# A change to a kernel

A Trainium2 kernel in raw Bass. Each change is traced through the code before it is run; then its result is given, and at the end why.

## The inputs

From the reference program:

~~~python
kernel_name = 'mk_conv_preact_d1_conv_nchw128_6e3da5'
_drawn_inputs = setup_inputs
def setup_inputs(seed: int = 0):
    np.random.seed(seed)
    _w = jnp.asarray
    def _rec_inputs():
        import jax
        import jax.numpy as jnp
        _gk = jax.random.key(seed)
        x = 7.22e-05 + 1 * jax.random.normal(jax.random.fold_in(_gk, 1), (16, 128, 64, 64), jnp.float32)
        return x
    x = _rec_inputs()
    def _L0_conv_setup():
        import jax, jax.numpy as jnp
        import numpy as np
        from jax import lax
        HIDDEN = 128
        def skew(x):
            B, C, H, W = x.shape
            Ws = W + H - 1
            rows = jnp.arange(H)[:, None]
            cols = jnp.arange(Ws)[None, :]
            src = cols - rows
            valid = (src >= 0) & (src < W)
            idx = jnp.clip(src, 0, W - 1)[None, None]
            g = jnp.take_along_axis(x, jnp.broadcast_to(idx, (B, C, H, Ws)), axis=3)
            return jnp.where(valid[None, None], g, jnp.zeros((), x.dtype))
        def unskew(y, W):
            B, C, H, Ws = y.shape
            idx = (jnp.arange(W)[None, :] + jnp.arange(H)[:, None])[None, None]
            return jnp.take_along_axis(y, jnp.broadcast_to(idx, (B, C, H, W)), axis=3)
        key = jax.random.key(seed)
        k1, k2, k3 = jax.random.split(key, 3)
        C = HIDDEN
        x = jax.random.normal(k1, (16, C, 64, 64), dtype=jnp.float32)
        w_is = jax.random.normal(k2, (4 * C, C), dtype=jnp.float32) * (1.0 / np.sqrt(C))
        b_is = jnp.zeros((4 * C,), dtype=jnp.float32)
        w_ss = jax.random.normal(k3, (4 * C, C, 2), dtype=jnp.float32) * (1.0 / np.sqrt(2 * C))
        b_ss = jnp.zeros((4 * C,), dtype=jnp.float32)
        return {'x': x, 'w_is': w_is, 'b_is': b_is, 'w_ss': w_ss, 'b_ss': b_ss}
    _L0_conv_all = _L0_conv_setup()
    _L0_conv_in = {k: v for k, v in _L0_conv_all.items() if k in ('w_is', 'b_is', 'w_ss', 'b_ss', )}
    del _L0_conv_all
    return {
        "x": x,
        "L0_conv_w_is": _L0_conv_in["w_is"],
        "L0_conv_b_is": _L0_conv_in["b_is"],
        "L0_conv_w_ss": _L0_conv_in["w_ss"],
        "L0_conv_b_ss": _L0_conv_in["b_ss"],
    }
def setup_inputs(seed=0):
    import zlib
    import numpy as np
    out = dict(_drawn_inputs(seed))
    spreads = {'L0_conv_b_is': (0.0, 0.1), 'L0_conv_b_ss': (0.0, 0.1)}
    factors = {}
    for name, (base, spread) in spreads.items():
        noise = np.random.default_rng([zlib.crc32(name.encode()), seed]).standard_normal(out[name].shape)
        drawn = base * np.exp(spread * noise) if base else spread * noise
        out[name] = jnp.asarray(drawn.astype(out[name].dtype))
    for name, factor in factors.items():
        out[name] = (out[name] * factor).astype(out[name].dtype)
    return out
~~~

## The kernel

This version passes the check below.

~~~python
from contextlib import ExitStack
import concourse.bass as bass
from concourse import mybir
P = 128
C = 128
H = W = 64
NB = 16
CH = 2
B = NB // CH
G = 4
Q = 4
STEPS = H + W - 1
GROUP = 4
GN_EPS = 1e-5
SUB = 512
PIECES = 4
STAGES = 3
XBUF = 3
HBUF = 2
F32 = mybir.dt.float32
F16 = mybir.dt.float16
I32 = mybir.dt.int32
ALU = mybir.AluOpType
ACT = mybir.ActivationFunctionType
AX_X = mybir.AxisListType.X
def plan_blocks():
    blocks, t = [], 0
    while t < STEPS:
        n = Q if t else Q - 1
        lo = max(0, t - (W - 1))
        hi = min(t + n, H - 1)
        blocks.append((t, n, lo, hi - lo + 1))
        t += n
    return blocks
BLOCKS = plan_blocks()
NBLK = len(BLOCKS)
CHUNKS = H * W // SUB
def diagonal(t):
    lo = max(0, t - (W - 1))
    return lo, min(t + 2, H) - lo
def row_enters(t):
    return t + 1 < STEPS and sum(diagonal(t + 1)) > sum(diagonal(t))
def run(start, step):
    for k, (_, n, _, _) in enumerate(BLOCKS):
        for i in range(n):
            for c in range(CH):
                if k == 0 and i == 0:
                    start(c)
                step(c, k, i)
def has_left(k):
    t0, n, lo, rows = BLOCKS[k]
    return t0 + n == lo + rows - 1
def share(k, i):
    each = -(-B // (BLOCKS[k][1] - 1))
    first = min(i * each, B)
    return first, min(each, B - first)
def prepares(k, i):
    return k + 1 < NBLK and i < BLOCKS[k][1] - 1
def normalised_last(c, k, i):
    other, j = (0, i) if c else (1, i - 1)
    return [(other, j)] if j >= 0 and prepares(k, j) else []
def shares_done(k, i):
    return 1 + sum(BLOCKS[j][1] - 1 for j in range(k)) + min(i + 1, BLOCKS[k][1] - 1)
OFFSET = [0]
for _t, _n, _lo, _rows in BLOCKS:
    OFFSET.append(OFFSET[-1] + _n * B * _rows)
TOTAL = OFFSET[-1]
MAXBLK = Q * B * H
def diagonal_lstm_program(nc, x, x_diag, w_all, b_is, b_ss, ident16, group_mean, out_diag):
    with ExitStack() as ctx:
        def sb(name, shape, dt):
            return ctx.enter_context(nc.sbuf_tensor(name, shape, dt))
        def sem(name):
            return ctx.enter_context(nc.semaphore(name))
        banks = [[ctx.enter_context(nc.psum_tensor(f"gate_{c}_{g}", [P, 512], F32)) for g in range(G)]
                 for c in range(CH)]
        w_nat = sb("w_nat", [P, G, 3, C], F32)
        w_split = sb("w_split", [P, 2, G, 3, C], F16)
        w_t = sb("w_t", [P, 2, G, 3, C], F16)
        ident = sb("ident", [P, P], F16)
        gmean = sb("gmean", [P, P], F32)
        bias_in = sb("bias_in", [P, 2, G], F32)
        bias = sb("bias", [P, G], F32)
        row_max = sb("row_max", [P, G], F32)
        row_exp = sb("row_exp", [P, G], I32)
        up = sb("up", [P, G], F32)
        down = sb("down", [P, G], F32)
        stage = sb("stage", [P, STAGES, H * W], F32)
        stats = sb("stats", [P, 2, CHUNKS, 6], F32)
        mask = sb("mask", [P, Q, Q], F32)
        half = sb("half", [P, B], F32)
        moments = sb("moments", [P, NB, 2], F32)
        dev = sb("dev", [P, 4, NB], F32)
        mean = sb("mean", [P, NB], F32)
        rstd = sb("rstd", [P, NB], F32)
        x_raw = sb("x_raw", [P, CH, XBUF, MAXBLK], F32)
        x_norm = sb("x_norm", [P, CH, MAXBLK], F32)
        x_hi = sb("x_hi", [P, CH, HBUF, MAXBLK], F16)
        x_lo = sb("x_lo", [P, CH, HBUF, MAXBLK], F16)
        h_hi = sb("h_hi", [P, CH, B, H + 1], F16)
        h_lo = sb("h_lo", [P, CH, B, H + 1], F16)
        cell = sb("cell", [P, CH, B, H], F32)
        h_out = sb("h_out", [P, CH, MAXBLK], F32)
        act_f = sb("act_f", [P, CH, B * H], F32)
        act_i = sb("act_i", [P, CH, B * H], F32)
        act_g = sb("act_g", [P, CH, B * H], F32)
        act_o = sb("act_o", [P, CH, B * H], F32)
        tanh_c = act_i
        s_consts = sem("consts_loaded")
        s_weights = sem("weights_loaded")
        s_stage = [[sem(f"stage_loaded_{j}_{part}") for part in range(PIECES)] for j in range(STAGES)]
        s_stage_read = sem("stage_chunks_read")
        s_mask = sem("mask_set")
        s_setup = sem("vector_setup_done")
        s_wsplit = sem("weights_split")
        s_wtrans = sem("weights_transposed")
        s_wready = sem("weights_ready")
        s_moments = sem("moments_of_image_ready")
        s_gm_in = sem("moments_ready")
        s_gm_out = sem("group_moments_ready")
        s_var = sem("variance_ready")
        s_rstd = sem("rstd_ready")
        s_init = sem("state_zeroed")
        s_x = [[sem(f"x_loaded_{c}_{j}") for j in range(XBUF)] for c in range(CH)]
        s_store = [[sem(f"out_stored_{c}_{j}") for j in range(XBUF)] for c in range(CH)]
        s_norm = [sem(f"x_normalised_{c}") for c in range(CH)]
        s_xhi = [sem(f"x_hi_ready_{c}") for c in range(CH)]
        s_xlo = [sem(f"x_lo_ready_{c}") for c in range(CH)]
        s_left = [sem(f"x_left_cleared_{c}") for c in range(CH)]
        s_pre = [[sem(f"gate_sum_{g}_{c}") for g in "figo"] for c in range(CH)]
        s_act = [[sem(f"gate_{g}_{c}") for g in "figo"] for c in range(CH)]
        s_fc = [sem(f"fc_ig_{c}") for c in range(CH)]
        s_c = [sem(f"cell_ready_{c}") for c in range(CH)]
        s_tc = [sem(f"tanh_cell_{c}") for c in range(CH)]
        s_h = [sem(f"h_ready_{c}") for c in range(CH)]
        s_hhi = [sem(f"h_hi_ready_{c}") for c in range(CH)]
        s_hlo = [sem(f"h_lo_ready_{c}") for c in range(CH)]
        s_new = [sem(f"new_rows_set_{c}") for c in range(CH)]
        s_out = [sem(f"out_added_{c}") for c in range(CH)]
        def block_ap(buf, k):
            _, n, _, rows = BLOCKS[k]
            return buf[:, 0:n * B * rows].rearrange("p (s b r) -> p s b r", s=n, b=B)
        def step_rows(buf, k, i):
            t0, _, first, _ = BLOCKS[k]
            lo, rows = diagonal(t0 + i)
            return block_ap(buf, k)[:, i, :, lo - first:lo - first + rows]
        def by_image(buf, rows):
            return buf[:, 0:B * rows].rearrange("p (b r) -> p b r", b=B)
        block = ctx.enter_context(nc.Block())
        @block.sync
        def _(sp):
            def load_image(m):
                if m >= STAGES:
                    sp.wait_ge(s_stage_read, CHUNKS * (m - STAGES + 1))
                for part in range(PIECES):
                    cols = slice(part * (H * W // PIECES), (part + 1) * (H * W // PIECES))
                    sp.dma_start(stage[:, m % STAGES, cols], x[m, :, cols]).then_inc(s_stage[m % STAGES][part], 16)
            def load(c, k):
                n = OFFSET[k + 1] - OFFSET[k]
                j = k % XBUF
                if k >= XBUF:
                    sp.wait_ge(s_store[c][j], 16 * (k // XBUF))
                sp.dma_start(x_raw[:, c, j, 0:n], x_diag[c, :, OFFSET[k]:OFFSET[k + 1]]).then_inc(s_x[c][j], 16)
            def store(c, k):
                t0, n, _, _ = BLOCKS[k]
                sp.wait_ge(s_out[c], t0 + n)
                size = OFFSET[k + 1] - OFFSET[k]
                sp.dma_start(out_diag[c, :, OFFSET[k]:OFFSET[k + 1]],
                             x_raw[:, c, k % XBUF, 0:size]).then_inc(s_store[c][k % XBUF], 16)
            load_image(0)
            sp.dma_start(w_nat[:], w_all).then_inc(s_weights, 16)
            sp.dma_start(bias_in[:, 0, :], b_is).then_inc(s_weights, 16)
            sp.dma_start(bias_in[:, 1, :], b_ss).then_inc(s_weights, 16)
            sp.dma_start(ident[:], ident16).then_inc(s_consts, 16)
            sp.dma_start(gmean[:], group_mean).then_inc(s_consts, 16)
            for m in range(1, NB):
                load_image(m)
                if m == B:
                    load(0, 0)
                    load(0, 1)
                    load(1, 0)
            load(1, 1)
            for c in range(CH):
                for k in range(2, XBUF):
                    load(c, k)
            for k in range(1, NBLK):
                for c in range(CH):
                    store(c, k - 1)
                    if k + XBUF - 1 < NBLK:
                        load(c, k + XBUF - 1)
            for c in range(CH):
                store(c, NBLK - 1)
            for c in range(CH):
                for j in range(XBUF):
                    sp.wait_ge(s_store[c][j], 16 * len(range(j, NBLK, XBUF)))
        @block.vector
        def _(dve):
            done = [0]
            def link(ins):
                done[0] += 1
                ins.then_inc(s_setup, 1)
                dve.wait_ge(s_setup, done[0])
            def chunk_stats(n):
                m, part = divmod(n, CHUNKS)
                piece = CHUNKS // PIECES
                if part % piece == 0:
                    dve.wait_ge(s_stage[m % STAGES][part // piece], 16 * (m // STAGES + 1))
                if part == 0 and m >= 2:
                    dve.wait_ge(s_moments, m - 1)
                nc.vector.bn_stats(stats[:, m % 2, part, :],
                                   stage[:, m % STAGES, part * SUB:(part + 1) * SUB]).then_inc(s_stage_read, 1)
            def image_moments(m):
                dve.wait_ge(s_stage_read, CHUNKS * (m + 1))
                nc.vector.bn_aggr(moments[:, m, :], stats[:, m % 2].rearrange("p n k -> p (n k)")).then_inc(s_moments, 1)
            def image_stats(first, end):
                for m in range(first, end):
                    for part in range(CHUNKS):
                        chunk_stats(m * CHUNKS + part)
                        if part == 0 and m > first:
                            image_moments(m - 1)
                image_moments(end - 1)
            def group_stats(c):
                own = slice(c * B, (c + 1) * B)
                deviation, variance, power, temp, centre, scale = (
                    buf[:, own] for buf in (dev[:, 0], dev[:, 1], dev[:, 2], dev[:, 3], mean, rstd))
                dve.wait_ge(s_gm_out, 2 * c + 1)
                nc.vector.tensor_copy(centre, banks[c][3][:, 0:B])
                link(nc.vector.tensor_tensor(deviation, moments[:, own, 0], banks[c][3][:, 0:B], ALU.subtract))
                link(nc.vector.tensor_tensor(deviation, deviation, deviation, ALU.mult))
                nc.vector.tensor_tensor(deviation, deviation, moments[:, own, 1], ALU.add).then_inc(s_gm_in, 1)
                dve.wait_ge(s_gm_out, 2 * c + 2)
                nc.vector.tensor_scalar(variance, banks[c][3][:, B:2 * B], GN_EPS, None, ALU.add).then_inc(s_var, 1)
                dve.wait_ge(s_rstd, c + 1)
                link(nc.vector.tensor_tensor(temp, power, power, ALU.mult))
                link(nc.vector.tensor_tensor(temp, temp, variance, ALU.mult))
                link(nc.vector.tensor_scalar(temp, temp, -0.5, 1.5, ALU.mult, ALU.add))
                link(nc.vector.tensor_tensor(scale, power, temp, ALU.mult))
            image_stats(0, 1)
            dve.wait_ge(s_weights, 48)
            nc.vector.tensor_tensor(bias[:], bias_in[:, 0, :], bias_in[:, 1, :], ALU.add)
            link(nc.vector.tensor_reduce(row_max[:], w_nat[:].rearrange("p g s i -> p g (s i)"), AX_X, ALU.max,
                                         apply_absolute_value=True))
            link(nc.vector.tensor_scalar(row_max[:], row_max[:], 2.0 ** -110, None, ALU.max))
            link(nc.vector.tensor_scalar(row_exp[:], row_max[:].bitcast(I32), 0x7F800000, None, ALU.bitwise_and))
            link(nc.vector.tensor_scalar(up[:].bitcast(I32), row_exp[:], -1.0, float(267 << 23), ALU.mult, ALU.add))
            link(nc.vector.tensor_scalar(down[:].bitcast(I32), row_exp[:], float(13 << 23), None, ALU.subtract))
            for g in range(G):
                last = nc.vector.tensor_scalar(w_split[:, 0, g].rearrange("p s i -> p (s i)"),
                                               w_nat[:, g].rearrange("p s i -> p (s i)"),
                                               up[:, g:g + 1], None, ALU.mult)
            link(last)
            for g in range(G):
                flat = w_nat[:, g].rearrange("p s i -> p (s i)")
                last = nc.vector.tensor_scalar(flat, flat, up[:, g:g + 1], None, ALU.mult)
            link(last)
            last = nc.vector.tensor_tensor(w_split[:, 1].rearrange("p g s i -> p (g s i)"),
                                           w_nat[:].rearrange("p g s i -> p (g s i)"),
                                           w_split[:, 0].rearrange("p g s i -> p (g s i)"), ALU.subtract)
            last.then_inc(s_wsplit, 1)
            image_stats(1, 2)
            wt = w_t[:].rearrange("p l g s i -> p (l g s i)")
            dve.wait_ge(s_wtrans, 1)
            for n in range(3):
                last = nc.vector.tensor_copy(wt[:, 1024 * n:1024 * n + 1024], banks[0][n][:].bitcast(F16))
            last.then_inc(s_wready, 1)
            def normalise(c, k, first, count):
                src = block_ap(x_raw[:, c, k % XBUF], k)
                dst = block_ap(x_norm[:, c], k)
                for b in range(first, first + count):
                    m = c * B + b
                    last = nc.vector.tensor_scalar(dst[:, :, b, :], src[:, :, b, :], mean[:, m:m + 1],
                                                   rstd[:, m:m + 1], ALU.subtract, ALU.mult)
                last.then_inc(s_norm[c], 1)
            def block_arrived(c, k):
                dve.wait_ge(s_x[c][k % XBUF], 16 * (k // XBUF + 1))
                if k > 0:
                    dve.wait_ge(s_xlo[c], shares_done(k - 2, BLOCKS[k - 2][1]) if k > 1 else 1)
            def cell_update(c, t):
                lo, rows = diagonal(t)
                cols = B * rows
                cc = cell[:, c, :, lo:lo + rows]
                if t > 0 and row_enters(t - 1):
                    dve.wait_ge(s_new[c], t)
                dve.wait_ge(s_act[c][0], t + 1)
                nc.vector.tensor_tensor(by_image(act_f[:, c], rows), by_image(act_f[:, c], rows), cc, ALU.mult)
                dve.wait_ge(s_act[c][2], t + 1)
                nc.vector.tensor_tensor(act_g[:, c, 0:cols], act_g[:, c, 0:cols], act_i[:, c, 0:cols],
                                        ALU.mult).then_inc(s_fc[c], 1)
                dve.wait_ge(s_fc[c], t + 1)
                nc.vector.tensor_tensor(cc, by_image(act_f[:, c], rows), by_image(act_g[:, c], rows),
                                        ALU.add).then_inc(s_c[c], 1)
            def hidden(c, k, i):
                t = BLOCKS[k][0] + i
                lo, rows = diagonal(t)
                left = slice(rows - 1, rows)
                h = by_image(h_out[:, c, i * B * H:(i + 1) * B * H], rows)
                hi, low = (buf[:, c, :, lo + 1:lo + 1 + rows] for buf in (h_hi, h_lo))
                o, tanh = by_image(act_o[:, c], rows), by_image(tanh_c[:, c], rows)
                if k > 0:
                    dve.wait_ge(s_out[c], BLOCKS[k - 1][0] + min(i + 1, BLOCKS[k - 1][1]))
                dve.wait_ge(s_tc[c], t + 1)
                last = nc.vector.tensor_tensor(hi, o, tanh, ALU.mult)
                if row_enters(t):
                    last = nc.vector.tensor_tensor(h_hi[:, c, :, rows + 1:rows + 2], o[:, :, left], tanh[:, :, left], ALU.mult)
                last.then_inc(s_hhi[c], 1)
                nc.vector.tensor_tensor(h, o, tanh, ALU.mult).then_inc(s_h[c], 1)
                if row_enters(t):
                    dve.wait_ge(s_c[c], t + 1)
                    nc.vector.tensor_scalar(cell[:, c, :, rows:rows + 1], cell[:, c, :, left], 1.0, None,
                                            ALU.mult).then_inc(s_new[c], 1)
                dve.wait_ge(s_h[c], t + 1)
                last = nc.vector.tensor_tensor(low, h, hi, ALU.subtract)
                if row_enters(t):
                    last = nc.vector.tensor_tensor(h_lo[:, c, :, rows + 1:rows + 2], h[:, :, left], hi[:, :, left], ALU.subtract)
                last.then_inc(s_hlo[c], 1)
            def step(c, k, i):
                cell_update(c, BLOCKS[k][0] + i)
                if prepares(k, i):
                    if i == 0:
                        block_arrived(c, k + 1)
                    normalise(c, k + 1, *share(k, i))
                hidden(c, k, i)
            def start(c):
                if c == 0:
                    image_stats(2, B)
                else:
                    image_stats(NB - 1, NB)
                group_stats(c)
                block_arrived(c, 0)
                normalise(c, 0, 0, B)
                if c == 0:
                    image_stats(B, NB - 1)
            run(start, step)
        @block.scalar
        def _(act):
            def split_high(c, k, first, count, n):
                act.wait_ge(s_norm[c], n)
                images = slice(first, first + count)
                nc.scalar.copy(block_ap(x_hi[:, c, k % HBUF], k)[:, :, images],
                               block_ap(x_norm[:, c], k)[:, :, images]).then_inc(s_xhi[c], 1)
            def gates(c, t):
                cols = B * diagonal(t)[1]
                for g, (buf, func) in enumerate(((act_f, ACT.Sigmoid), (act_i, ACT.Sigmoid),
                                                 (act_g, ACT.Tanh), (act_o, ACT.Sigmoid))):
                    act.wait_ge(s_pre[c][g], t + 1)
                    nc.scalar.activation(buf[:, c, 0:cols], banks[c][g][:, 0:cols], func, bias=bias[:, g:g + 1],
                                         scale=down[:, g:g + 1]).then_inc(s_act[c][g], 1)
            def tanh_cell(c, t):
                lo, rows = diagonal(t)
                act.wait_ge(s_c[c], t + 1)
                nc.scalar.activation(by_image(tanh_c[:, c], rows), cell[:, c, :, lo:lo + rows],
                                     ACT.Tanh).then_inc(s_tc[c], 1)
            def step(c, k, i):
                t0 = BLOCKS[k][0]
                gates(c, t0 + i)
                for other, j in normalised_last(c, k, i):
                    if j == 0 and k > 0:
                        act.wait_ge(s_pre[other][3], t0)
                    split_high(other, k + 1, *share(k, j), shares_done(k, j))
                tanh_cell(c, t0 + i)
            run(lambda c: split_high(c, 0, 0, B, 1), step)
        @block.gpsimd
        def _(pool):
            def split_low(c, k, first, count, n):
                pool.wait_ge(s_xhi[c], n)
                images = slice(first, first + count)
                nc.gpsimd.tensor_tensor(block_ap(x_lo[:, c, k % HBUF], k)[:, :, images],
                                        block_ap(x_norm[:, c], k)[:, :, images],
                                        block_ap(x_hi[:, c, k % HBUF], k)[:, :, images],
                                        ALU.subtract).then_inc(s_xlo[c], 1)
            def clear_left(c, k, n):
                _, steps, _, rows = BLOCKS[k]
                keep = mask[:, 0:steps, 0:steps].unsqueeze(2).to_broadcast([P, steps, B, steps])
                pool.wait_ge(s_xlo[c], n)
                for buf in (x_hi, x_lo):
                    left = block_ap(buf[:, c, k % HBUF], k)[:, :, :, rows - steps:rows]
                    last = nc.gpsimd.tensor_tensor(left, left, keep, ALU.mult)
                last.then_inc(s_left[c], 1)
            def add_x(c, k, i):
                t = BLOCKS[k][0] + i
                pool.wait_ge(s_h[c], t + 1)
                here = step_rows(x_raw[:, c, k % XBUF], k, i)
                h = by_image(h_out[:, c, i * B * H:(i + 1) * B * H], diagonal(t)[1])
                nc.gpsimd.tensor_tensor(here, here, h, ALU.add).then_inc(s_out[c], 1)
            def step(c, k, i):
                for other, j in normalised_last(c, k, i):
                    split_low(other, k + 1, *share(k, j), shares_done(k, j))
                    if not prepares(k, j + 1) and has_left(k + 1):
                        clear_left(other, k + 1, shares_done(k, j))
                add_x(c, k, i)
            def start(c):
                own = slice(c * B, (c + 1) * B)
                pool.wait_ge(s_var, c + 1)
                nc.gpsimd.tensor_tensor(dev[:, 2, own], dev[:, 1, own], half[:, 0:B], ALU.pow).then_inc(s_rstd, 1)
                split_low(c, 0, 0, B, 1)
                clear_left(c, 0, 1)
            nc.gpsimd.memset(half[:], -0.5)
            nc.gpsimd.memset(mask[:], 0.0).then_inc(s_mask, 1)
            pool.wait_ge(s_mask, 1)
            for s in range(1, Q):
                nc.gpsimd.memset(mask[:, s, 0:s], 1.0).then_inc(s_mask, 1)
            nc.gpsimd.memset(h_hi[:], 0.0)
            nc.gpsimd.memset(h_lo[:], 0.0)
            nc.gpsimd.memset(cell[:], 0.0).then_inc(s_init, 1)
            pool.wait_ge(s_mask, Q)
            run(start, step)
        @block.tensor
        def _(pe):
            pe.wait_ge(s_consts, 32)
            pe.wait_ge(s_wsplit, 1)
            n = 0
            for l in range(2):
                for g in range(G):
                    for s in range(3):
                        dst = banks[0][n // 8][:].bitcast(F16)[:, (n % 8) * C:(n % 8 + 1) * C]
                        last = nc.tensor.transpose(dst, w_split[:, l, g, s, :], ident[:])
                        n += 1
            last.then_inc(s_wtrans, 1)
            def start(c):
                if c == 0:
                    pe.wait_ge(s_init, 1)
                    pe.wait_ge(s_wready, 1)
                pe.wait_ge(s_moments, (c + 1) * B)
                nc.tensor.matmul(banks[c][3][:, 0:B], gmean[:], moments[:, c * B:(c + 1) * B, 0],
                                 start=True, stop=True).then_inc(s_gm_out, 1)
                pe.wait_ge(s_gm_in, c + 1)
                nc.tensor.matmul(banks[c][3][:, B:2 * B], gmean[:], dev[:, 0, c * B:(c + 1) * B],
                                 start=True, stop=True).then_inc(s_gm_out, 1)
                pe.wait_ge(s_var, c + 1)
            IS, SHIFT, OWN = 0, 1, 2
            def input_products(c, k, i):
                rows = diagonal(BLOCKS[k][0] + i)[1]
                hi = step_rows(x_hi[:, c, k % HBUF], k, i)
                low = step_rows(x_lo[:, c, k % HBUF], k, i)
                for g in range(G):
                    out = by_image(banks[c][g], rows)
                    nc.tensor.matmul(out, w_t[:, 0, g, IS, :], hi, start=True, stop=False)
                    nc.tensor.matmul(out, w_t[:, 1, g, IS, :], hi, start=False, stop=False)
                    nc.tensor.matmul(out, w_t[:, 0, g, IS, :], low, start=False, stop=False)
            def state_products(c, t):
                lo, rows = diagonal(t)
                high_of, low_of = ({part: buf[:, c, :, first:first + rows] for part, first in ((SHIFT, lo), (OWN, lo + 1))}
                                   for buf in (h_hi, h_lo))
                out = [by_image(banks[c][g], rows) for g in range(G)]
                def high(g):
                    for part in (SHIFT, OWN):
                        for l in range(2):
                            nc.tensor.matmul(out[g], w_t[:, l, g, part, :], high_of[part], start=False, stop=False)
                def low(g):
                    nc.tensor.matmul(out[g], w_t[:, 0, g, SHIFT, :], low_of[SHIFT], start=False, stop=False)
                    nc.tensor.matmul(out[g], w_t[:, 0, g, OWN, :], low_of[OWN],
                                     start=False, stop=True).then_inc(s_pre[c][g], 1)
                if t > 0:
                    pe.wait_ge(s_hhi[c], t)
                high(0)
                high(1)
                if t > 0:
                    pe.wait_ge(s_hlo[c], t)
                low(0)
                low(1)
                for g in (2, 3):
                    high(g)
                    low(g)
            def step(c, k, i):
                t = BLOCKS[k][0] + i
                if i == 0 and has_left(k):
                    pe.wait_ge(s_left[c], k + 1)
                elif i == 0:
                    pe.wait_ge(s_xlo[c], shares_done(k - 1, BLOCKS[k - 1][1]))
                if t > 0:
                    pe.wait_ge(s_act[c][3], t)
                input_products(c, k, i)
                state_products(c, t)
            run(start, step)
def _diagonal_index():
    import numpy as np
    image, row, col = [], [], []
    for t0, n, lo, rows in BLOCKS:
        t, b, r = np.meshgrid(np.arange(t0, t0 + n), np.arange(B), np.arange(lo, lo + rows), indexing="ij")
        image.append(b.ravel())
        row.append(r.ravel())
        col.append((t - r).ravel())
    image, row, col = (np.concatenate(a) for a in (image, row, col))
    return image, row, col, (col >= 0) & (col < W)
def kernel(x, L0_conv_w_is, L0_conv_b_is, L0_conv_w_ss, L0_conv_b_ss):
    import numpy as np
    import concourse.bacc as bacc
    from concourse.bass_utils import run_bass_kernel_spmd
    x = np.asarray(x)
    w_is, b_is, w_ss, b_ss = (np.asarray(a) for a in (L0_conv_w_is, L0_conv_b_is, L0_conv_w_ss, L0_conv_b_ss))
    order = [1, 2, 3, 0]
    parts = np.stack([w_is, w_ss[:, :, 0], w_ss[:, :, 1]], axis=1)
    w_all = parts.reshape(G, C, 3, C)[order].transpose(1, 0, 2, 3)
    image, row, col, pixel = _diagonal_index()
    chains = x.reshape(CH, B, C, H, W)
    x_diag = np.zeros((CH, C, TOTAL), x.dtype)
    for c in range(CH):
        x_diag[c][:, pixel] = chains[c][image[pixel], :, row[pixel], col[pixel]].T
    arrays = {
        "x": np.ascontiguousarray(x.reshape(NB, C, H * W)),
        "x_diag": x_diag,
        "w_all": np.ascontiguousarray(w_all),
        "b_is": np.ascontiguousarray(b_is.reshape(G, C)[order].T),
        "b_ss": np.ascontiguousarray(b_ss.reshape(G, C)[order].T),
        "ident16": np.eye(P, dtype=np.float16),
        "group_mean": np.kron(np.eye(C // GROUP), np.full((GROUP, GROUP), 1.0 / GROUP)).astype(np.float32),
    }
    nc = bacc.Bacc("TRN2", target_bir_lowering=False, num_devices=1)
    args = [nc.dram_tensor(f"in_{n}", a.shape, mybir.dt.from_np(a.dtype), kind="ExternalInput").ap()
            for n, a in arrays.items()]
    args.append(nc.dram_tensor("out_diag", (CH, C, TOTAL), F32, kind="ExternalOutput").ap())
    diagonal_lstm_program(nc, *args)
    result = run_bass_kernel_spmd(nc, [{f"in_{n}": a for n, a in arrays.items()}], core_ids=[0])
    got = result.results[0]["out_diag"]
    out = np.empty((CH, B, C, H, W), got.dtype)
    for c in range(CH):
        out[c][image[pixel], :, row[pixel], col[pixel]] = got[c][:, pixel].T
    return out.reshape(NB, C, H, W)
~~~

## The check

Each version is built for the chip and then run in the instruction-level simulator with its race detector on. The run must end, and the outputs must be finite and agree with the reference within bounds. A version can fail by a data race, a semaphore race, a deadlock, NaN or inf, wrong values, a read of memory that it has not written, or a refusal by the build. The simulator fills memory that was never written with NaN and refuses most reads of bytes that still belong to an earlier tile.

## Change 1, to the kernel above

~~~diff
--- before.py
+++ after.py
@@ -14,6 +14,7 @@
 GN_EPS = 1e-5
 SUB = 512
 PIECES = 4
+NARROW = 16
 STAGES = 3
 XBUF = 3
 HBUF = 2
@@ -112,6 +113,8 @@
         s_stage_read = sem("stage_chunks_read")
         s_mask = sem("mask_set")
         s_setup = sem("vector_setup_done")
+        s_scales = sem("weight_scales_ready")
+        s_whi = sem("weights_high_ready")
         s_wsplit = sem("weights_split")
         s_wtrans = sem("weights_transposed")
         s_wready = sem("weights_ready")
@@ -123,6 +126,7 @@
         s_init = sem("state_zeroed")
         s_x = [[sem(f"x_loaded_{c}_{j}") for j in range(XBUF)] for c in range(CH)]
         s_store = [[sem(f"out_stored_{c}_{j}") for j in range(XBUF)] for c in range(CH)]
+        s_centred = [sem(f"x_centred_{c}") for c in range(CH)]
         s_norm = [sem(f"x_normalised_{c}") for c in range(CH)]
         s_xhi = [sem(f"x_hi_ready_{c}") for c in range(CH)]
         s_xlo = [sem(f"x_lo_ready_{c}") for c in range(CH)]
@@ -212,24 +216,31 @@
             def image_moments(m):
                 dve.wait_ge(s_stage_read, CHUNKS * (m + 1))
                 nc.vector.bn_aggr(moments[:, m, :], stats[:, m % 2].rearrange("p n k -> p (n k)")).then_inc(s_moments, 1)
-            def image_stats(first, end):
+            def image_stats(first, end, done=0):
                 for m in range(first, end):
-                    for part in range(CHUNKS):
+                    for part in range(done if m == first else 0, CHUNKS):
                         chunk_stats(m * CHUNKS + part)
                         if part == 0 and m > first:
                             image_moments(m - 1)
                 image_moments(end - 1)
             def group_stats(c):
                 own = slice(c * B, (c + 1) * B)
+                def meanwhile(n):
+                    if c == 0:
+                        for part in range(2 * n, 2 * n + 2):
+                            chunk_stats(B * CHUNKS + part)
                 deviation, variance, power, temp, centre, scale = (
                     buf[:, own] for buf in (dev[:, 0], dev[:, 1], dev[:, 2], dev[:, 3], mean, rstd))
+                meanwhile(0)
                 dve.wait_ge(s_gm_out, 2 * c + 1)
                 nc.vector.tensor_copy(centre, banks[c][3][:, 0:B])
                 link(nc.vector.tensor_tensor(deviation, moments[:, own, 0], banks[c][3][:, 0:B], ALU.subtract))
                 link(nc.vector.tensor_tensor(deviation, deviation, deviation, ALU.mult))
                 nc.vector.tensor_tensor(deviation, deviation, moments[:, own, 1], ALU.add).then_inc(s_gm_in, 1)
+                meanwhile(1)
                 dve.wait_ge(s_gm_out, 2 * c + 2)
                 nc.vector.tensor_scalar(variance, banks[c][3][:, B:2 * B], GN_EPS, None, ALU.add).then_inc(s_var, 1)
+                meanwhile(2)
                 dve.wait_ge(s_rstd, c + 1)
                 link(nc.vector.tensor_tensor(temp, power, power, ALU.mult))
                 link(nc.vector.tensor_tensor(temp, temp, variance, ALU.mult))
@@ -242,30 +253,20 @@
                                          apply_absolute_value=True))
             link(nc.vector.tensor_scalar(row_max[:], row_max[:], 2.0 ** -110, None, ALU.max))
             link(nc.vector.tensor_scalar(row_exp[:], row_max[:].bitcast(I32), 0x7F800000, None, ALU.bitwise_and))
-            link(nc.vector.tensor_scalar(up[:].bitcast(I32), row_exp[:], -1.0, float(267 << 23), ALU.mult, ALU.add))
-            link(nc.vector.tensor_scalar(down[:].bitcast(I32), row_exp[:], float(13 << 23), None, ALU.subtract))
-            for g in range(G):
-                last = nc.vector.tensor_scalar(w_split[:, 0, g].rearrange("p s i -> p (s i)"),
-                                               w_nat[:, g].rearrange("p s i -> p (s i)"),
-                                               up[:, g:g + 1], None, ALU.mult)
-            link(last)
-            for g in range(G):
-                flat = w_nat[:, g].rearrange("p s i -> p (s i)")
-                last = nc.vector.tensor_scalar(flat, flat, up[:, g:g + 1], None, ALU.mult)
-            link(last)
-            last = nc.vector.tensor_tensor(w_split[:, 1].rearrange("p g s i -> p (g s i)"),
-                                           w_nat[:].rearrange("p g s i -> p (g s i)"),
-                                           w_split[:, 0].rearrange("p g s i -> p (g s i)"), ALU.subtract)
-            last.then_inc(s_wsplit, 1)
-            image_stats(1, 2)
-            wt = w_t[:].rearrange("p l g s i -> p (l g s i)")
-            dve.wait_ge(s_wtrans, 1)
-            for n in range(3):
-                last = nc.vector.tensor_copy(wt[:, 1024 * n:1024 * n + 1024], banks[0][n][:].bitcast(F16))
-            last.then_inc(s_wready, 1)
-            def normalise(c, k, first, count):
+            nc.vector.tensor_scalar(up[:].bitcast(I32), row_exp[:], -1.0, float(267 << 23), ALU.mult, ALU.add)
+            nc.vector.tensor_scalar(down[:].bitcast(I32), row_exp[:], float(13 << 23), None, ALU.subtract).then_inc(s_scales, 1)
+            def normalise(c, k, first, count, n):
                 src = block_ap(x_raw[:, c, k % XBUF], k)
                 dst = block_ap(x_norm[:, c], k)
+                _, steps, _, rows = BLOCKS[k]
+                if rows <= NARROW:
+                    src, dst = (v[:, :, first:first + count, :] for v in (src, dst))
+                    m = slice(c * B + first, c * B + first + count)
+                    each = lambda v: v[:, m].unsqueeze(1).unsqueeze(3).to_broadcast([P, steps, count, rows])
+                    nc.vector.tensor_tensor(dst, src, each(mean), ALU.subtract).then_inc(s_centred[c], 1)
+                    dve.wait_ge(s_centred[c], n)
+                    nc.vector.tensor_tensor(dst, dst, each(rstd), ALU.mult).then_inc(s_norm[c], 1)
+                    return
                 for b in range(first, first + count):
                     m = c * B + b
                     last = nc.vector.tensor_scalar(dst[:, :, b, :], src[:, :, b, :], mean[:, m:m + 1],
@@ -318,18 +319,18 @@
                 if prepares(k, i):
                     if i == 0:
                         block_arrived(c, k + 1)
-                    normalise(c, k + 1, *share(k, i))
+                    normalise(c, k + 1, *share(k, i), shares_done(k, i))
                 hidden(c, k, i)
             def start(c):
                 if c == 0:
-                    image_stats(2, B)
+                    image_stats(1, B)
                 else:
                     image_stats(NB - 1, NB)
                 group_stats(c)
                 block_arrived(c, 0)
-                normalise(c, 0, 0, B)
+                normalise(c, 0, 0, B, 1)
                 if c == 0:
-                    image_stats(B, NB - 1)
+                    image_stats(B, NB - 1, done=6)
             run(start, step)
         @block.scalar
         def _(act):
@@ -358,6 +359,17 @@
                         act.wait_ge(s_pre[other][3], t0)
                     split_high(other, k + 1, *share(k, j), shares_done(k, j))
                 tanh_cell(c, t0 + i)
+            act.wait_ge(s_scales, 1)
+            for g in range(G):
+                nc.scalar.activation(w_split[:, 0, g], w_nat[:, g], ACT.Identity, scale=up[:, g:g + 1])
+            for g in range(G):
+                last = nc.scalar.activation(w_nat[:, g], w_nat[:, g], ACT.Identity, scale=up[:, g:g + 1])
+            last.then_inc(s_whi, 1)
+            wt = w_t[:].rearrange("p l g s i -> p (l g s i)")
+            act.wait_ge(s_wtrans, 1)
+            for n in range(3):
+                last = nc.scalar.copy(wt[:, 1024 * n:1024 * n + 1024], banks[0][n][:].bitcast(F16))
+            last.then_inc(s_wready, 1)
             run(lambda c: split_high(c, 0, 0, B, 1), step)
         @block.gpsimd
         def _(pool):
@@ -402,6 +414,10 @@
             nc.gpsimd.memset(h_hi[:], 0.0)
             nc.gpsimd.memset(h_lo[:], 0.0)
             nc.gpsimd.memset(cell[:], 0.0).then_inc(s_init, 1)
+            pool.wait_ge(s_whi, 1)
+            nc.gpsimd.tensor_tensor(w_split[:, 1].rearrange("p g s i -> p (g s i)"),
+                                    w_nat[:].rearrange("p g s i -> p (g s i)"),
+                                    w_split[:, 0].rearrange("p g s i -> p (g s i)"), ALU.subtract).then_inc(s_wsplit, 1)
             pool.wait_ge(s_mask, Q)
             run(start, step)
         @block.tensor
~~~

### Trace

1. Hunks in order.
 - `NARROW = 16` is a new constant.
 - New semaphores are `s_scales`, `s_whi` and `s_centred[c]`.
 - `image_stats` takes `done`. `group_stats` gets `meanwhile(n)`, which issues chunk statistics of image 8 when c is 0.
 - The DVE weight split, `image_stats(1, 2)` and the transposed-weight copies go. `up`/`down` lose their links and `down` increments `s_scales`.
 - `normalise` takes `n` and has a two-instruction path for `rows <= NARROW`.
 - Call sites pass `shares_done(k, i)` or 1. `start` uses `image_stats(1, B)` and `done=6`.
 - ACT scales `w_nat` into `w_split[:, 0]`, scales `w_nat` in place, and later copies `banks[0][0..2]` to `w_t`.
 - Pool subtracts into `w_split[:, 1]` and increments `s_wsplit`.

2. Weight chain: does every reader follow its writer? DVE waits `s_weights` 48, links through `row_exp`, then writes `up` and `down`. `s_scales` rides on `down`, the later of two instructions on a strict FIFO engine. ACT waits `s_scales` 1, so the DMA of `w_nat`, the reduce that read it, `up`, `down` and `bias` all precede. Pool waits `s_whi` 1 before reading `w_nat` and `w_split[:, 0]`. PE waits `s_wsplit` 1. Each cross-engine edge has a wait.

3. The removed `link(last)` stood between reading `w_nat[:, g]` and overwriting it. Now ACT issues four reads and then four in-place writes with no wait. Can the write of g=0 catch the read of g=0? The Trainium skill gives ScalarE a strict FIFO queue but measures about 93 ns of overlap between back-to-back ACTIVATEs. Three other ACTIVATEs of 384 elements each lie between the read and the write of one g, so a one-neighbour overlap does not reach. The last read (g=3) and first write (g=0) touch different bytes. No page states how a detector treats this pair; it leaves a small doubt.

4. Operands: `scale=up[:, g:g + 1]` is a [P, 1] pointer, the form `gates` uses. `up` is a power of two, so scaling is exact before rounding to fp16. The `banks[0][n]` reads as fp16 are SBUF-bound reads of PSUM, legal for ScalarE at element alignment. The Pool subtraction takes SBUF operands only. PE touches bank 3 only after `s_wready` 1, and DVE reads bank 3 after that, so ACT's reads of banks 0 to 2 have no partner.

5. Statistics order: `CHUNKS` is 4096/512 = 8 and each piece holds two chunks. `image_stats(0, 1)` then `image_stats(1, 8)` give moments 0 to 7. `meanwhile(0..2)` issues chunks 64 to 69, image 8 parts 0 to 5. Part 0 waits `s_moments` 7, so image 6's `bn_aggr` has released `stats[:, 0]`. The pieces wait `s_stage[2][part]` at 48, the third load of slot 2. That load waits `s_stage_read` 48, already passed once images 0 to 5 are read. `image_stats(8, 15, done=6)` adds parts 6 and 7, then part 0 of image 9, then `image_moments(8)`, which needs 72 and has 73. Nothing is skipped or repeated.

6. Can the early handshakes stop? SP's load of image 8 needs only DVE reads already issued. PE's transposes need Pool, Pool needs ACT, and ACT needs DVE's `s_scales`, none of which depends on group statistics. That order is acyclic.

7. Narrow `normalise` shapes: `dst` is [P, steps, count, rows], three free dims, and `each(mean)` broadcasts [P, 1, count, 1] to the same shape. That fits three 3-D patterns. All operands start at partition 0, so the two-quadrant rule is not engaged. The in-place multiply is behind `dve.wait_ge(s_centred[c], n)`, and the arithmetic remains (x - mean) * rstd.

8. Does `n` equal the number of `s_centred[c]` increments? The increment is in the `rows <= NARROW` branch only. The wide loop ends with `last.then_inc(s_norm[c], 1)` and never touches `s_centred`. Yet `shares_done(k, i)` counts shares of every block.

9. Blocks by hand:
 - Block 0: t=0, n=3, rows 4.
 - Block 1: t=3, rows 8. Block 2: t=7, rows 12. Block 3: t=11, rows 16.
 - Block 4: t=15, rows 20, wide.
 - Block k has t = 3 + 4(k-1), so `NBLK` is 32.
 - Block 27: t=107, lo=44, rows 20, wide. Block 28: t=111, lo=48, rows 16, narrow again. Block 31: rows 4.

10. First trips for chain 0. Block 0: n=1, count 1. Block 1, prepared at k=0 in two shares: `shares_done(0, 0)` = 2 and `shares_done(0, 1)` = 3, counts 2 and 3. Block 2 gives 4 to 6 and block 3 gives 7 to 9, all equal. Middle: block 4 onward takes the loop, so `s_centred[0]` stays at 9 while the ordinal climbs by 3 a block.

11. Block 28, first share, prepared at k=27, i=0: `shares_done(27, 0)` = 1 + (2 + 26·3) + 1 = 82. The subtraction raises `s_centred[0]` from 9 to 10, and DVE then waits for 82. Only that queue increments this semaphore, and it is stopped. No other increment exists in the printed code.

12. Consequence: DVE at t=107 never reaches `hidden(0, 27, 0)`, so `s_hhi[0]`, `s_h[0]` and `s_out[0]` stop. PE, ACT, Pool and SP then block behind DVE and the run cannot end. The wait depends on no timing, so every schedule meets it.

13. Weighing: the certain fault is the ordinal of step 11. The unguarded ACT reuse in step 3 would appear earlier in the run if it counted as a race. The forecast is a hang on chain 0 when block 28 is first normalised.

Verdict before the run: it deadlocks (chance of passing: 3 in 100).

### Result

The version deadlocked.

~~~text
DeadlockException: Deadlock detected!
simulate(): machine quiescent with 59 timeline(s) still parked — deadlock:
  core 0 I-17483: parked on SemWait { wait: SyncWait { sync_type: semaphore, id: 174, ant_name: Some("h_hi_ready_0"), wait_mode: sem_ge_imm, wait_value: Some(108), wait_reg: None }, receive_overhead_ns: 29 }
  core 0 I
~~~

## Trying a fix

Step 11 found it. The printed entry, `h_hi_ready_0` at 108, is PE's wait at t=108 for the `hidden` of t=107 that step 12 leaves unreached; the rest is cut. The repair must wait for each chain's actual number of narrow subtractions, 10 at that share, not 82.

~~~diff
--- before.py
+++ after.py
@@ -256,5 +256,6 @@
             nc.vector.tensor_scalar(up[:].bitcast(I32), row_exp[:], -1.0, float(267 << 23), ALU.mult, ALU.add)
             nc.vector.tensor_scalar(down[:].bitcast(I32), row_exp[:], float(13 << 23), None, ALU.subtract).then_inc(s_scales, 1)
-            def normalise(c, k, first, count, n):
+            centred = [0] * CH
+            def normalise(c, k, first, count):
                 src = block_ap(x_raw[:, c, k % XBUF], k)
                 dst = block_ap(x_norm[:, c], k)
@@ -265,5 +266,6 @@
                     each = lambda v: v[:, m].unsqueeze(1).unsqueeze(3).to_broadcast([P, steps, count, rows])
                     nc.vector.tensor_tensor(dst, src, each(mean), ALU.subtract).then_inc(s_centred[c], 1)
-                    dve.wait_ge(s_centred[c], n)
+                    centred[c] += 1
+                    dve.wait_ge(s_centred[c], centred[c])
                     nc.vector.tensor_tensor(dst, dst, each(rstd), ALU.mult).then_inc(s_norm[c], 1)
                     return
@@ -320,5 +322,5 @@
                     if i == 0:
                         block_arrived(c, k + 1)
-                    normalise(c, k + 1, *share(k, i), shares_done(k, i))
+                    normalise(c, k + 1, *share(k, i))
                 hidden(c, k, i)
             def start(c):
@@ -329,5 +331,5 @@
                 group_stats(c)
                 block_arrived(c, 0)
-                normalise(c, 0, 0, B, 1)
+                normalise(c, 0, 0, B)
                 if c == 0:
                     image_stats(B, NB - 1, done=6)
~~~

Each chain's `centred[c]` rises once per narrow subtraction: 9 through block 3, unchanged over the wide blocks, then 10 to 21 over blocks 28 to 31. Every wait therefore names its own increment, which is already issued. `s_norm` keeps its counts, and no storage or semaphore is added. The remaining risk is a fault after t=107, or the in-place ACT scaling of step 3 if races are reported late; the earlier narrow blocks make the first unlikely, and the run as far as t=107 the second. Chance of passing: 93 in 100.

The patched version passed the check.

The patched version passed: the hang is gone, no fault after t=107 showed, and the in-place ACT scaling raised no objection; it was not run on a chip. The patch cures the fault. The subtraction still precedes the multiply by the one wait that the change meant, so no order is added and no part of the change is given up. The printed code shows no other `s_centred` wait to mend.

## Why change 1 failed

The rule comes from the code: a wait's threshold must be a count that the increments of its own semaphore can reach. `shares_done(k, i)` counts every call of `normalise` for a chain, so it fits `s_norm[c]`, which each call raises once. It fits `s_xhi[c]` and `s_xlo[c]` as well, since each share raises each of them once. Before the change `normalise` had no wait inside and took no count. A chip would hang too, because the threshold is unreachable on every schedule; that is not run.

The trace in hindsight. Step 11 decided it, resting on step 8 and the block widths of step 9; step 12 named the first `hidden` that is not reached.

The doubt of step 3, the ACT reads of `w_nat` followed by in-place writes with no wait, remains in the patched version. That version ran with the race detector on without objection, so the checker accepts the pair. The orderings of steps 5 and 6 also stand unchanged in the patched version.

To carry over. When a change adds a semaphore inside only one branch of a helper, recount its increments over a run that leaves the branch and comes back, and compare that count with a threshold borrowed from a counter of all calls.
